# A change to a kernel

A Trainium2 kernel in raw Bass for eight cores. Each change is traced through the code before it is run; then its result is given, and at the end why.

## The inputs

From the reference program:

~~~python
kernel_name = 'mk_seq_postln_d1_jaxref_1024_6d8f92'
def setup_inputs(seed: int = 0):
    np.random.seed(seed)
    _w = jnp.asarray
    def _L0_attn_setup():
        import jax, jax.numpy as jnp
        import numpy as np
        import math
        B, S, DM, H = (4, 4096, 1024, 16)
        HD = DM // H
        key = jax.random.key(seed)
        ks = jax.random.split(key, 5)
        def xavier(k, shape):
            bound = math.sqrt(6.0 / (shape[0] + shape[1]))
            return jax.random.uniform(k, shape, jnp.float32, -bound, bound)
        return {'x': jax.random.normal(ks[0], (B, S, DM), jnp.float32), 'Wq': xavier(ks[1], (DM, DM)), 'Wk': xavier(ks[2], (DM, DM)), 'Wv': xavier(ks[3], (DM, DM)), 'Wfc': xavier(ks[4], (DM, DM))}
    _L0_attn_in = _L0_attn_setup()
    def _L0_ffn_setup():
        import jax, jax.numpy as jnp
        import numpy as np
        B, S, DIM = (4, 4096, 1024)
        BASE_COUPLING = 0.1
        NUM_CYCLES = 3
        def _gelu(x):
            return jax.nn.gelu(x, approximate=False)
        def _coupling_net(h, w1, b1, w2, b2, w3, b3, w4, b4):
            h = _gelu(h @ w1 + b1)
            h = _gelu(h @ w2 + b2)
            h = _gelu(h @ w3 + b3)
            return jax.nn.sigmoid(h @ w4 + b4)
        def _global_net(h, w1, b1, w2, b2, w3, b3):
            h = _gelu(h @ w1 + b1)
            h = _gelu(h @ w2 + b2)
            return jax.nn.sigmoid(h @ w3 + b3)
        def _twist(x):
            o_r, o_i, p_r, p_i = jnp.split(x, 4, axis=-1)
            return jnp.concatenate([p_r, -p_i, -o_r, o_i], axis=-1)
        key = jax.random.key(seed)
        ks = jax.random.split(key, 9)
        d = DIM
        def w(k, fan_in, fan_out):
            return jax.random.normal(k, (fan_in, fan_out), dtype=jnp.float32) / np.sqrt(fan_in).astype(np.float32)
        inp = {'x': jax.random.normal(ks[0], (B, S, d), dtype=jnp.float32)}
        cn_dims = [(d, d), (d, d // 2), (d // 2, d // 4), (d // 4, 1)]
        for i, (a, b) in enumerate(cn_dims):
            inp[f'cn_w{i + 1}'] = w(ks[1 + i], a, b)
            inp[f'cn_b{i + 1}'] = jnp.zeros((b,), dtype=jnp.float32)
        gc_dims = [(d, d // 2), (d // 2, d // 4), (d // 4, 1)]
        for i, (a, b) in enumerate(gc_dims):
            inp[f'gc_w{i + 1}'] = w(ks[5 + i], a, b)
            inp[f'gc_b{i + 1}'] = jnp.zeros((b,), dtype=jnp.float32)
        inp['adaptive_range'] = jnp.full((1,), 0.2, dtype=jnp.float32)
        return inp
    _L0_ffn_in = _L0_ffn_setup()
    _d = {
        "L0_attn_x": _L0_attn_in["x"],
        "L0_attn_Wq": _L0_attn_in["Wq"],
        "L0_attn_Wk": _L0_attn_in["Wk"],
        "L0_attn_Wv": _L0_attn_in["Wv"],
        "L0_attn_Wfc": _L0_attn_in["Wfc"],
        "L0_ffn_cn_w1": _L0_ffn_in["cn_w1"],
        "L0_ffn_cn_b1": _L0_ffn_in["cn_b1"],
        "L0_ffn_cn_w2": _L0_ffn_in["cn_w2"],
        "L0_ffn_cn_b2": _L0_ffn_in["cn_b2"],
        "L0_ffn_cn_w3": _L0_ffn_in["cn_w3"],
        "L0_ffn_cn_b3": _L0_ffn_in["cn_b3"],
        "L0_ffn_cn_w4": _L0_ffn_in["cn_w4"],
        "L0_ffn_cn_b4": _L0_ffn_in["cn_b4"],
        "L0_ffn_gc_w1": _L0_ffn_in["gc_w1"],
        "L0_ffn_gc_b1": _L0_ffn_in["gc_b1"],
        "L0_ffn_gc_w2": _L0_ffn_in["gc_w2"],
        "L0_ffn_gc_b2": _L0_ffn_in["gc_b2"],
        "L0_ffn_gc_w3": _L0_ffn_in["gc_w3"],
        "L0_ffn_gc_b3": _L0_ffn_in["gc_b3"],
        "L0_ffn_adaptive_range": _L0_ffn_in["adaptive_range"],
    }
    _x0 = _d["L0_attn_x"]
    _d["L0_attn_x"] = jax.random.normal(jax.random.fold_in(jax.random.key(seed), 1), (16, 2048, 1024), dtype=_x0.dtype)
    del _x0
    return _d
~~~

## The kernel

This version passes the check below. Parts that the changes do not touch are left out, as marked.

~~~python
import numpy as np
from contextlib import ExitStack
import concourse.bass as bass
import concourse.mybir as mybir
from concourse.bass_utils import run_bass_kernel_spmd
F32 = mybir.dt.float32
BF16 = mybir.dt.bfloat16
AF = mybir.ActivationFunctionType
ALU = mybir.AluOpType
AX = mybir.AxisListType
NCORES = 8
NTOK = 4096
D = 1024
NB = 8
NU = 128
NT = 32
LN_EPS = 1e-5
# ... lines 18 to 27 left out
IDX = {}
def add_dense(kind, a, c, slot=None):
    IDX[(kind, a, c)] = len(DENSE)
# ... lines 31 to 33 left out
def plan():
    f = 0
    for t in range(NSLOT):
        p, r = t % 16, t // 16
        if t >= LAG_FC and (t - LAG_FC) % 4 == 0 and (t - LAG_FC) // 4 < NT:
# ... lines 39 to 41 left out
        elif r < NB and p in QKV_ORD:
            for ch in (2 * QKV_ORD[p], 2 * QKV_ORD[p] + 1):
                add_dense("VQK"[ch // 8], r, ch % 8, t)
        elif r == NB and p in QKV_ORD:
# ... lines 46 to 48 left out
    for n in range(1, NB):
# ... lines 50 to 52 left out
N_ATT_DENSE = IDX[("Y", 1, 0)]
EVN, ADDN, BANK, PREV = [], [], [], []
_last = {}
for _i, (_k, _a, _c) in enumerate(DENSE):
    EVN.append((EVN[-1] if EVN else 0) + (0 if _k == "FC" else 1))
# ... lines 58 to 62 left out
def build_nc():
    nc = bass.Bass("TRN2", target_bir_lowering=False)
    es = ExitStack()
    def din(name, shape):
        return nc.dram_tensor(name, shape, F32, kind="ExternalInput")
    dxT = din("xT", [NB, 128, 4096])
# ... lines 69 to 73 left out
    dw4 = din("w4", [128, 256])
# ... lines 75 to 81 left out
    dout = nc.dram_tensor("out", [NTOK, D], F32, kind="ExternalOutput")
    sD_ = nc.dram_tensor("s_scr", [NT, 128, D], F32, kind="Internal")
    x1D = nc.dram_tensor("x1_scr", [NT, 128, D], BF16, kind="Internal")
    gD = nc.dram_tensor("g_scr", [NB, 1536], F32, kind="Internal")
    vD = nc.dram_tensor("v_scr", [2, 512, D], BF16, kind="Internal")
    BASE = (nc.sbuf_base + 63) // 64 * 64
    def at(name, cols, dtype, o):
        t = nc.alloc_sbuf_tensor_at(name, [128, cols], dtype, offset=BASE + o)
        assert BASE + o + cols * mybir.dt.size(dtype) <= nc.sbuf_top, name
        return t
# ... lines 92 to 118 left out
    w4 = at("w4", 256, BF16, 18432)
# ... lines 120 to 122 left out
    gcol = [at("gcol%d" % i, 12, F32, 29696 + 64 * i) for i in range(2)]
    coef = [at("coef%d" % i, 20, F32, 29824 + 128 * i) for i in range(2)]
    ctmp = at("ctmp", 128, F32, 30080)
    yY = [at("Y0", 4096, F32, 147712), at("Y1", 4096, F32, 98304)]
    zZ = [at("Z0", 4096, F32, 81920), at("Z1", 4096, F32, 114688)]
    h1 = [at("h1%d" % i, 4096, BF16, 131072 + 8192 * i) for i in range(2)]
    h2 = at("h2", 2048, BF16, 164096)
    h3 = at("h3", 1024, BF16, 168192)
    th = at("th", 512, F32, 170240)
    tmp = [at("tmp%d" % i, 512, F32, 172288 + 2048 * i) for i in range(4)]
    tmv = [at("tmv%d" % i, 512, F32, o) for i, o in enumerate((207104, 30720))]
    A1 = [at("A1%d" % i, 512, F32, o) for i, o in enumerate(
        (18944, 20992, 23040, 25088, 27136, 61440, 63488, 205056))]
# ... lines 136 to 141 stand in the diff
        co[0] += (cols * mybir.dt.size(dtype) + 31) // 32 * 32
        return t
    pk = col("pk_sb", 24, F32)
    st = col("st", NT * 12, F32)
    ag = col("ag", NT * 2, F32)
    rs = col("rs", NT, F32)
    vt = col("vt", 4, F32)
    red = col("red", NT * 8, F32)
    mhalf = col("mhalf", 4, F32)
    cc = col("cc", 8, F32)
# ... lines 152 to 158 left out
    S = [bank("S0"), bank("S1")]
    TB = bank("T")
    AVB = bank("AV")
    XB = bank("X")
    DB = [bank("D0"), bank("D1"), bank("D2")]
    L2B = [S[0], S[1], TB, AVB]
    L3B = [XB, DB[2]]
    TBh = TB[:, :].bitcast(BF16)
    XBh = XB[:, :].bitcast(BF16)
    def sem(name):
# ... lines 169 to 176 stand in the diff
    sNM, sRC, sNORM, sAVo, sADD, sBN, sAG, sXB, sRED, sG, sM, sV, sA, sFN, sCO, sWN, sGC, sMB, sB = (
# ... lines 178 to 183 stand in the diff
    dMK, dID, dPK, dW1, dW2, dG, dGs = (sem(n) for n in ("dMK", "dID", "dPK", "dW1", "dW2", "dG", "dGs"))
    B1C, B2C, B3C, GB1, GB2 = 0, 8, 12, 15, 19
    def tensor_program(te):
        def scores(u):
            b, uu = divmod(u, 16)
            if u == 0:
                te.wait_ge(dMK, 32)
            if uu % 8 == 0:
                te.wait_ge(dQK[uu // 8], (96, 64)[uu // 8] * (b + 1))
            if u >= 2:
                te.wait_ge(sEXP, u - 1)
            for g in range(4):
                o = uu * 512 + g
                mm = te.matmul(S[u % 2][:, g * 128:(g + 1) * 128],
                               bass.AP(QX, o, [[8192, 72], [4, 128]]),
                               bass.AP(KX, o, [[8192, 72], [4, 128]]),
                               start=True, stop=True)
            mm.then_inc(sS, 1)
        def transposes(u):
# ... lines 203 to 207 left out
            for g in range(4):
                mm = te.transpose(TBh[:, g * 128:(g + 1) * 128],
                                  Pn[u % 3][:, g * 128:(g + 1) * 128], ident[:, :])
            mm.then_inc(sT, 1)
        def weighted_sum(u):
# ... lines 213 to 221 left out
            for g in range(4):
                mm = te.matmul(AVB[:, g * 128:(g + 1) * 128],
# ... lines 224 to 226 left out
            mm.then_inc(sAV, 1)
        def x1_transposes(j):
# ... lines 229 to 231 left out
            for k in range(8):
                mm = te.transpose(XBh[:, k * 128:(k + 1) * 128],
                                  x1b[j % 2][:, k * 128:(k + 1) * 128], ident[:, :])
            mm.then_inc(sX, 1)
        def dense(i):
            kind, a, c = DENSE[i]
            if PREV[i] is not None:
                te.wait_ge(sEV, EVN[PREV[i]])
                if ADDN[PREV[i]]:
                    te.wait_ge(sADD, ADDN[PREV[i]])
            if c == 0:
# ... lines 243 to 255 left out
                if kind == "Z" and a == 0:
                    te.wait_ge(sWN, 1)
            out = DB[BANK[i]][:, :]
            for k in range(8):
# ... lines 260 to 265 left out
                else:
                    if kind == "Z" and k < 4:
                        l = w1n[:, k * 1024 + c * 128: k * 1024 + c * 128 + 128]
                    else:
                        w = {"Q": wq, "K": wk, "Y": w1, "Z": w1}[kind]
                        kk = k - 4 if kind == "Z" else k
                        l = w[:, kk * 1024 + c * 128: kk * 1024 + c * 128 + 128]
                    r = xT[a % 2][:, k * 512:(k + 1) * 512]
                mm = te.matmul(out, l, r, start=(k == 0), stop=(k == 7))
            mm.then_inc(sDN, 1)
        def layer2(q, ks):
# ... lines 277 to 288 left out
            for k in ks:
                if c == 0:
                    te.wait_ge(sHA, 8 * n + k + 1)
                else:
                    te.wait_ge(sHB, 16 * n + 8 * (c - 1) + k + 1)
                for m in range(4):
                    mm = te.matmul(L2B[m][:, :], w2[:, k * 512 + m * 128: k * 512 + m * 128 + 128],
                                   h1[q % 2][:, k * 512:(k + 1) * 512],
                                   start=(k == 0), stop=(k == 7))
            if ks[-1] == 7:
                mm.then_inc(sL2, 1)
        def layer3(q):
            if q == 0:
                te.wait_ge(sXe, NT)
                te.wait_ge(sEV, EVN[N_ATT_DENSE - 1])
                te.wait_ge(sADD, 2 * NT)
            else:
                te.wait_ge(sTH, q)
            for k in range(4):
                te.wait_ge(sH2, 4 * q + k + 1)
                for m in range(2):
                    mm = te.matmul(L3B[m][:, :], w3[:, k * 256 + m * 128: k * 256 + m * 128 + 128],
                                   h2[:, k * 512:(k + 1) * 512], start=(k == 0), stop=(k == 3))
            mm.then_inc(sL3, 1)
        def layer4(q):
            te.wait_ge(sH3, 2 * q + 2)
            for k in range(2):
# ... lines 316 to 321 stand in the diff
            for m in range(4):
                for k in range(8):
                    mm = te.matmul(S[0][:, m * 2: m * 2 + 2], gw1[:, k * 512 + m * 128: k * 512 + m * 128 + 128],
                                   gc[:, k * 2: k * 2 + 2], start=(k == 0), stop=(k == 7))
            mm.then_inc(sGP, 1)
        def global2():
            te.wait_ge(sGA, 1)
            for m in range(2):
                for k in range(4):
                    mm = te.matmul(S[1][:, m * 2: m * 2 + 2], gw2[:, k * 256 + m * 128: k * 256 + m * 128 + 128],
                                   gh1[:, k * 2: k * 2 + 2], start=(k == 0), stop=(k == 3))
            mm.then_inc(sGP, 1)
        def global3():
            te.wait_ge(sGA, 2)
            for k in range(2):
                mm = te.matmul(TB[:, 0:2], gw3[:, k * 128:(k + 1) * 128], gh2[:, k * 2: k * 2 + 2],
                               start=(k == 0), stop=(k == 1))
            mm.then_inc(sGP, 1)
        for t in range(NSLOT):
# ... lines 341 to 355 left out
            if t >= LAG_X and (t - LAG_X) % 4 == 0 and (t - LAG_X) // 4 < NT:
                x1_transposes((t - LAG_X) // 4)
        for n in range(NB):
            q = 3 * n
            f = [IDX[("YZ"[i // 8], n + 1, i % 8)] for i in range(16)] if n + 1 < NB else []
            if n > 0:
                for i in f[0:1]:
                    dense(i)
                layer3(q)
# ... lines 365 to 370 stand in the diff
            else:
                dense(f[1])
                layer3(q)
                dense(f[2])
                global1()
                dense(f[3])
                global2()
                layer4(q)
                global3()
                dense(f[4])
                dense(f[5])
                f = f[6:]
            layer2(q + 1, range(0, 4))
            for i in f[0:1]:
                dense(i)
            layer2(q + 1, range(4, 8))
            for i in f[1:2]:
                dense(i)
            layer3(q + 1)
# ... lines 390 to 395 stand in the diff
            for i in f[6:7]:
                dense(i)
            layer2(q + 2, range(3, 6))
            for i in f[7:8]:
                dense(i)
            layer2(q + 2, range(6, 8))
            for i in f[8:9]:
                dense(i)
# ... lines 404 to 410 stand in the diff
        def exps(u):
            a.wait_ge(sNM, u + 1)
            if u >= 2:
                a.wait_ge(sNORM, u - 1)
            for g in range(4):
                j = (u % 3) * 4 + g
                ins = a.activation(Pe[u % 2][:, g * 128:(g + 1) * 128], S[u % 2][:, g * 128:(g + 1) * 128],
                                   AF.Exp, bias=nm[:, j:j + 1], scale=1.0, accum_out=ls[:, j:j + 1])
            ins.then_inc(sEXP, 1)
        def evict(i):
            kind, b, c = DENSE[i]
            src = DB[BANK[i]][:, :]
            a.wait_ge(sDN, i + 1)
            if kind == "V":
# ... lines 425 to 427 left out
                a.activation(Vs[v % 2][:, (c % 2) * 512: (c % 2) * 512 + 512], src, AF.Copy).then_inc(sEV, 1)
            elif kind == "Q":
                if c == 0 and b >= 1:
                    a.wait_ge(dQK[1], 64 * b)
                a.activation(bass.AP(Qs, c * 32, [[4096, 128], [256, 16], [1, 32]]),
                             src.rearrange("p (u t) -> p u t", u=16), AF.Copy, scale=0.125).then_inc(sEV, 1)
            elif kind == "K":
                a.activation(bass.AP(Ks, c * 32, [[4096, 128], [256, 16], [1, 32]]),
                             src.rearrange("p (u t) -> p u t", u=16), AF.Copy).then_inc(sEV, 1)
            else:
                if b == 0 and kind == "Z":
                    a.wait_ge(dQK[1], 64 * NB)
                if b == 1:
                    a.wait_ge(sS, NU)
                if b >= 2:
                    a.wait_ge(sA, 16 * (b - 1))
                dst = (yY if kind == "Y" else zZ)[b % 2]
                a.activation(dst[:, c * 512:(c + 1) * 512], src, AF.Copy).then_inc(sEV, 1)
        def evict_pt(u):
            a.wait_ge(sT, u + 1)
            if u >= 2:
                a.wait_ge(sAV, u - 1)
            a.activation(PT[u % 2][:, :], TBh[:, 0:512], AF.Copy).then_inc(sPT, 1)
        def evict_even(u):
            j = u // 4
            a.wait_ge(sAV, u + 1)
            if u % 4 == 0 and j >= 4:
                a.wait_ge(sDN, IDX[("FC", j - 4, 1)] + 1)
            a.activation(bass.AP(attT, (j % 4) * 1024 + (u % 4) * 32, [[4096, 64], [8, 4], [128, 8], [1, 8]]),
                         bass.AP(AVB, 0, [[512, 64], [128, 4], [8, 8], [1, 8]]), AF.Copy).then_inc(sAVe, 1)
        def evict_x1(j):
            a.wait_ge(sX, j + 1)
# ... lines 460 to 463 left out
        def gelu_first(n, k):
            q = 3 * n
            a.wait_ge(sEV, EVN[IDX[("Y", n, k)]])
            if q >= 2:
                a.wait_ge(sL2, q - 1)
            else:
                a.wait_ge(sAV, NU)
            a.activation(h1[q % 2][:, k * 512:(k + 1) * 512], yY[n % 2][:, k * 512:(k + 1) * 512],
                         AF.Gelu, bias=pk[:, B1C + k:B1C + k + 1]).then_inc(sHA, 1)
        def gelu_next(q, k):
            n, c = divmod(q, 3)
            u = 16 * n + 8 * (c - 1) + k
            a.wait_ge(sA, u + 1)
            if q >= 2:
                a.wait_ge(sL2, q - 1)
            src = A1[k] if c == 1 else tmp[k % 4]
            a.activation(h1[q % 2][:, k * 512:(k + 1) * 512], src[:, :], AF.Gelu, bias=pk[:, B1C + k:B1C + k + 1]).then_inc(sHB, 1)
        def gelu2(q):
            a.wait_ge(sL2, q + 1)
            if q >= 1:
                a.wait_ge(sL3, q)
            for m in range(4):
                a.activation(h2[:, m * 512:(m + 1) * 512], L2B[m][:, :], AF.Gelu,
                             bias=pk[:, B2C + m:B2C + m + 1]).then_inc(sH2, 1)
        def gelu3(q):
# ... lines 489 to 494 stand in the diff
        def tanh(q):
            a.wait_ge(sL4, q + 1)
            if q >= 1:
                a.wait_ge(sG, q)
# ... lines 499 to 504 stand in the diff
            a.wait_ge(sCF, n + 1)
            a.wait_ge(dSL[j % 3], 16 * (j // 3 + 1))
            if j >= 3:
                a.wait_ge(dO[j % 3], 32 * (j // 3))
            a.activation(oT[j % 3][:, 0:512], sL[j % 3][:, 0:512], AF.Identity,
                         bias=cf[:, 12 + i:13 + i], scale=cf[:, i:i + 1])
            a.activation(oT[j % 3][:, 512:1024], sL[j % 3][:, 512:1024], AF.Identity,
                         bias=cf[:, 16 + i:17 + i], scale=cf[:, i:i + 1]).then_inc(sFA, 1)
        def gelu_global(out, src, w, colbase):
            for m in range(w):
                ins = a.activation(out[:, m * 2:m * 2 + 2], src[:, m * 2:m * 2 + 2], AF.Gelu,
                                   bias=pk[:, colbase + m:colbase + m + 1])
            ins.then_inc(sGA, 1)
        for t in range(NSLOT):
# ... lines 519 to 536 left out
            if t >= LAG_X and (t - LAG_X) % 4 == 0 and (t - LAG_X) // 4 < NT:
                evict_x1((t - LAG_X) // 4)
        for n in range(NB):
            q = 3 * n
            f = [IDX[("YZ"[i // 8], n + 1, i % 8)] for i in range(16)] if n + 1 < NB else []
            prev = [4 * (n - 1) + i for i in range(3)] if n > 0 else []
            more = n + 1 < NB
            if n > 0:
# ... lines 545 to 549 left out
                tanh(q)
# ... lines 551 to 559 left out
            else:
# ... lines 561 to 564 left out
                a.wait_ge(sGP, 1)
                gelu_global(gh1, S[0], 4, GB1)
                evict(f[3])
                a.wait_ge(sGP, 2)
                gelu_global(gh2, S[1], 2, GB2)
                tanh(q)
                a.wait_ge(sGP, 3)
                a.activation(gth[:, :], TB[:, 0:2], AF.Tanh, bias=cc[:, 1:2], scale=0.5).then_inc(sGA, 1)
# ... lines 573 to 583 left out
            if n >= 2:
                final_a(4 * (n - 2) + 3)
            gelu2(q + 1)
            for i in f[1:2]:
                evict(i)
            gelu3(q + 1)
            for i in f[2:3]:
                evict(i)
            tanh(q + 1)
# ... lines 593 to 598 stand in the diff
                gelu_first(n + 1, 3)
            gelu_next(q + 2, 0)
            for i in f[4:5]:
                evict(i)
            gelu_next(q + 2, 1)
            gelu_next(q + 2, 2)
            for i in f[5:6]:
                evict(i)
            gelu_next(q + 2, 3)
# ... lines 608 to 615 left out
            gelu_next(q + 2, 6)
            if more:
                gelu_first(n + 1, 6)
            gelu_next(q + 2, 7)
            for i in f[7:8]:
                evict(i)
            if more:
                gelu_first(n + 1, 7)
            gelu2(q + 2)
# ... lines 625 to 640 stand in the diff
            if u >= 3:
                v.wait_ge(sEXP, u - 2)
            j = (u % 3) * 4
            v.tensor_reduce(nm[:, j:j + 4], S[u % 2][:, :].rearrange("p (g t) -> p g t", g=4),
                            AX.X, ALU.max, negate=True).then_inc(sNM, 1)
        def normalise(u):
            j = (u % 3) * 4
            v.wait_ge(sEXP, u + 1)
            v.reciprocal(rl[:, j:j + 4], ls[:, j:j + 4]).then_inc(sRC, 1)
            v.wait_ge(sRC, u + 1)
            if u >= 3:
                v.wait_ge(sT, u - 2)
            v.tensor_tensor(Pn[u % 3][:, :].rearrange("p (g t) -> p g t", g=4),
                            Pe[u % 2][:, :].rearrange("p (g t) -> p g t", g=4),
                            bass.AP(rl, j, [[12, 128], [1, 4], [0, 128]]), ALU.mult).then_inc(sNORM, 1)
        def evict_odd(u):
            j = u // 4
            v.wait_ge(sAVe, u + 1)
            if u % 4 == 0 and j >= 4:
                v.wait_ge(sDN, IDX[("FC", j - 4, 1)] + 1)
            v.tensor_copy(bass.AP(attT, 64 * 4096 + (j % 4) * 1024 + (u % 4) * 32,
                                  [[4096, 64], [8, 4], [128, 8], [1, 8]]),
                          bass.AP(AVB, 64, [[512, 64], [128, 4], [8, 8], [1, 8]])).then_inc(sAVo, 1)
        def residual(i):
            _, j, h = DENSE[i]
            v.wait_ge(sDN, i + 1)
# ... lines 667 to 670 left out
            v.tensor_tensor(sT_[j % 2][:, h * 512:(h + 1) * 512], DB[BANK[i]][:, :],
                            xr[j % 2][:, h * 512:(h + 1) * 512], ALU.add).then_inc(sADD, 1)
# ... lines 673 to 679 left out
        def x1_bf(j):
            v.wait_ge(sRS, j + 1)
            if j >= 2:
                v.wait_ge(sX, j - 1)
            v.tensor_scalar(x1b[j % 2][:, :], sT_[j % 2][:, :], ag[:, j * 2:j * 2 + 1], rs[:, j:j + 1],
                            ALU.subtract, ALU.mult).then_inc(sXB, 1)
        def token_sum(j):
            v.wait_ge(sXe, j + 1)
            v.tensor_reduce(red[:, j * 8:j * 8 + 8], x1T[j % 2][:, :].rearrange("p (k t) -> p k t", k=8),
                            AX.X, ALU.add).then_inc(sRED, 1)
        def coupling(q):
            n, c = divmod(q, 3)
            v.wait_ge(sTH, q + 1)
            if n >= 2 and c == 0:
                v.wait_ge(dGs, 16 * (n - 1))
            v.tensor_scalar(G[n % 2][:, c * 512:(c + 1) * 512], th[:, :], cc[:, 3:4],
                            cc[:, 4 + n // 4:5 + n // 4], ALU.mult, ALU.add).then_inc(sG, 1)
        def cycle_two(n):
            g1 = G[n % 2][:, 0:512]
            y, z = yY[n % 2], zZ[n % 2]
            v.wait_ge(sG, 3 * n + 1)
            v.wait_ge(sEV, EVN[IDX[("Z", n, 7)]])
            if n >= 1:
                v.wait_ge(sHB, 16 * n)
            for k in range(9):
                if k < 8:
                    if k >= 4:
                        v.wait_ge(sA, 16 * n + k - 3)
                    v.tensor_tensor(tmp[k % 4][:, :], z[:, k * 512:(k + 1) * 512], g1, ALU.mult).then_inc(sM, 1)
                if k >= 1:
                    v.wait_ge(sM, 16 * n + k)
                    v.tensor_tensor(A1[k - 1][:, :], tmp[(k - 1) % 4][:, :],
                                    y[:, (k - 1) * 512:k * 512], ALU.add).then_inc(sA, 1)
        def second_product(n, ks):
            g1 = G[n % 2][:, 0:512]
            y, z = yY[n % 2], zZ[n % 2]
            for k in list(ks) + [ks[-1] + 1]:
                if k in ks:
                    if 8 * n + k >= 2:
                        v.wait_ge(sB, 8 * n + k - 1)
                    v.tensor_tensor(tmv[k % 2][:, :], y[:, k * 512:(k + 1) * 512], g1, ALU.mult).then_inc(sMB, 1)
                if k - 1 in ks:
                    v.wait_ge(sMB, 8 * n + k)
                    v.wait_ge(sM, 16 * n + 8)
                    v.tensor_tensor(z[:, (k - 1) * 512:k * 512], z[:, (k - 1) * 512:k * 512],
                                    tmv[(k - 1) % 2][:, :], ALU.subtract).then_inc(sB, 1)
        def cycle_three(n):
            g2 = G[n % 2][:, 512:1024]
# ... lines 728 to 730 left out
            for k in range(9):
                if k < 8:
                    if k < 4:
                        v.wait_ge(sA, u0)
# ... lines 735 to 737 left out
                    v.tensor_tensor(tmp[k % 4][:, :], z[:, k * 512:(k + 1) * 512], g2, ALU.mult).then_inc(sM, 1)
                if k >= 1:
                    v.wait_ge(sM, u0 + k)
                    v.tensor_tensor(tmp[(k - 1) % 4][:, :], tmp[(k - 1) % 4][:, :],
                                    A1[k - 1][:, :], ALU.add).then_inc(sA, 1)
        def final_v(j):
            n, i = divmod(j, 4)
            cf = coef[n % 2]
            v.wait_ge(sFA, j + 1)
            o, s = oT[j % 3], sL[j % 3]
            v.scalar_tensor_tensor(o[:, 0:512], s[:, 512:1024], cf[:, 4 + i:5 + i], o[:, 0:512],
                                   ALU.mult, ALU.add)
            v.scalar_tensor_tensor(o[:, 512:1024], s[:, 0:512], cf[:, 8 + i:9 + i], o[:, 512:1024],
                                   ALU.mult, ALU.add).then_inc(sFN, 1)
        v.wait_ge(dPK, 16)
        v.tensor_scalar(cc[:, 0:1], pk[:, 14:15], 0.5, None, ALU.mult)
        v.tensor_scalar(cc[:, 1:2], pk[:, 21:22], 0.5, None, ALU.mult)
        v.tensor_scalar(cc[:, 2:3], pk[:, 22:23], 0.7, None, ALU.mult)
        v.tensor_scalar(cc[:, 3:4], pk[:, 22:23], 0.3, None, ALU.mult).then_inc(sCO, 1)
        for t in range(NSLOT):
# ... lines 758 to 769 left out
            if fc:
                statistics(DENSE[fc[0]][1])
            jx = t - LAG_FC - 1
            if jx >= 0 and jx % 4 == 0 and jx // 4 < NT:
                x1_bf(jx // 4)
            jr = t - LAG_X - 1
            if jr >= 0 and jr % 4 == 0 and jr // 4 < NT:
                token_sum(jr // 4)
            if t == 126:
# ... lines 779 to 784 stand in the diff
        v.wait_ge(sRED, NT + 1)
        v.tensor_scalar(bass.AP(gc, 0, [[16, 128], [1, 2], [2, 8]]),
                        bass.AP(gsum, 0, [[16, 128], [8, 2], [1, 8]]),
                        1.0 / 2048.0, None, ALU.mult).then_inc(sGC, 1)
        v.wait_ge(sGA, 3)
        v.wait_ge(sCO, 1)
        v.tensor_scalar(cc[:, 4:6], gth[:, :], cc[:, 2:3], 0.1, ALU.mult, ALU.add).then_inc(sCO, 1)
        v.wait_ge(sCO, 2)
        for n in range(NB):
# ... lines 794 to 811 stand in the diff
                g.wait_ge(sDN, IDX[("K", b - 2, 7)] + 1)
            g.dma_start(xT[b % 2][:, :], dxT.ap()[b]).then_inc(dXT[b % 2], 16)
        def rstd(j):
            g.wait_ge(sAG, j + 1)
            g.tensor_scalar(vt[:, 0:1], ag[:, j * 2 + 1:j * 2 + 2], LN_EPS, None, ALU.add)
            g.drain()
            g.tensor_tensor(rs[:, j:j + 1], vt[:, 0:1], mhalf[:, 0:1], ALU.pow).then_inc(sRS, 1)
        def coefficients(n):
            cf, gg = coef[n % 2], gcol[n % 2]
            g1, g2, g3 = gg[:, 0:4], gg[:, 4:8], gg[:, 8:12]
            r = rs[:, 4 * n:4 * n + 4]
            def w(i):
                return ctmp[:, 4 * i:4 * i + 4]
            def stc(o):
                return bass.AP(st, 48 * n + o, [[NT * 12, 128], [12, 4]])
            def agc(o):
                return bass.AP(ag, 8 * n + o, [[NT * 2, 128], [2, 4]])
            g.wait_ge(sAG, 4 * n + 4)
# ... lines 830 to 888 stand in the diff
        g.dma_start(wk[:, :], dwk.ap()).then_inc(dWA[2], 16)
        load_x(1)
        g.dma_start(QX[64:72, :], dmu.ap()).then_inc(dMK, 16)
        g.dma_start(KX[64:72, :], dmw.ap()).then_inc(dMK, 16)
        g.dma_start(ident[:, :], did.ap()).then_inc(dID, 16)
        g.dma_start(wfc[:, :], dwfc.ap()).then_inc(dWA[3], 16)
        g.memset(mhalf[:, :], -0.5)
        g.memset(V2[0][:, 4096:4160], 0.0)
        g.memset(V2[1][:, 4096:4160], 0.0).then_inc(sPAD, 1)
        g.drain()
        for t in range(NSLOT):
            if t % 16 == 0 and 2 <= t // 16 + 1 < NB:
                load_x(t // 16 + 1)
            if t == 118:
                g.wait_ge(sDN, IDX[("V", NB - 1, 7)] + 1)
                g.dma_start(w1[:, :], dw1.ap()).then_inc(dW1, 16)
            if t == 127:
                g.wait_ge(sDN, IDX[("K", NB - 1, 7)] + 1)
                g.dma_start(w2[:, :], dw2.ap()).then_inc(dW2, 16)
                g.dma_start(w3[:, :], dw3.ap()).then_inc(dW2, 16)
                g.dma_start(w4[:, :], dw4.ap()).then_inc(dW2, 16)
# ... lines 910 to 913 left out
            if jf >= 0 and jf % 4 == 0 and jf // 4 < NT:
                rstd(jf // 4)
        for n in range(NB):
            coefficients(n)
    def sync_program(s):
# ... lines 919 to 922 left out
        def store_v(v):
            b, tt = divmod(v, 4)
            s.wait_ge(sEV, EVN[IDX[("V", b, 2 * tt + 1)]])
            if b >= 2 and tt == 0:
                s.wait_ge(dVl[b % 2], 256 * (b // 2))
            for i in range(4):
                row = (b % 2) * 512 + (tt * 4 + i) * 4
                s.dma_start(bass.AP(vD, row * D, [[64 * D, 8], [D, 4], [1, D]]),
                            Vs[v % 2][i * 32:(i + 1) * 32, :]).then_inc(dVs[v % 2], 16)
        def gather_v(b):
            s.wait_ge(dVs[0], 128 * (b + 1))
            s.wait_ge(dVs[1], 128 * (b + 1))
            if b >= 2:
                s.wait_ge(sAV, 16 * (b - 1))
            for h in range(16):
                s.dma_start(bass.AP(V2[b % 2], h * 8 * 4160, [[4160, 8], [64, 64], [1, 64]]),
                            bass.AP(vD, (b % 2) * 512 * D + (2 * (h % 8) + h // 8) * 64, [[64 * D, 8], [D, 64], [1, 64]])
                            ).then_inc(dVl[b % 2], 16)
        def shuffle(src, dst, half, c0=0, nc_=8):
            for par in range(2):
                s.dma_start(bass.AP(dst, half * 4096 + par * 256 + c0 * 32, [[8192, 64], [512, 8], [1, nc_ * 32]]),
                            bass.AP(src, par * 64 * 4096 + half * 2048 + c0 * 32,
                                    [[4096, 64], [256, 8], [1, nc_ * 32]])
                            ).then_inc(dQK[half], 16)
        def load_x1(n):
            b = IDX[("Z", n - 2, 7)] if n >= 2 else IDX[("K", 6 + n, 7)]
            s.wait_ge(sDN, b + 1)
            s.wait_ge(dX1[0], 32 * (n + 1))
            s.wait_ge(dX1[1], 32 * (n + 1))
            for i in range(4):
                s.dma_start(bass.AP(xT[n % 2], i * 128, [[4096, 128], [512, 8], [1, 128]]),
                            bass.AP(x1D, (4 * n + i) * 128 * D, [[D, 128], [128, 8], [1, 128]])
                            ).then_inc(dX1L[n % 2], 16)
        def load_s(j):
            if j >= 3:
                s.wait_ge(sFN, j - 2)
            else:
                s.wait_ge(sXB, NT)
                s.wait_ge(dSst[0], 16 * (NT // 2))
                s.wait_ge(dSst[1], 16 * (NT // 2))
            s.dma_start(sL[j % 3][:, :], sD_.ap()[j]).then_inc(dSL[j % 3], 16)
        def store_out(j):
            s.wait_ge(sFN, j + 1)
            s.dma_start(dout.ap()[j * 128:(j + 1) * 128, 768:1024], oT[j % 3][:, 0:256]).then_inc(dO[j % 3], 16)
            s.dma_start(dout.ap()[j * 128:(j + 1) * 128, 0:768], oT[j % 3][:, 256:1024]).then_inc(dO[j % 3], 16)
        def gather_g(n):
            s.wait_ge(sG, 3 * n + 3)
            if n >= 2:
                s.wait_ge(sCF, n - 1)
            s.dma_start(gD.ap()[n:n + 1, :], G[n % 2][0:1, :]).then_inc(dGs, 16)
            s.wait_ge(dGs, 16 * (n + 1))
            s.dma_start(gcol[n % 2][:, :], bass.AP(gD, n * 1536, [[1, 128], [128, 12]]),
                        allow_slow_non_contiguous=True).then_inc(dG, 16)
# ... lines 976 to 978 left out
        for t in range(NSLOT):
            p, b = t % 16, t // 16
            if b < NB and p in (1, 2, 4, 5):
                store_v(4 * b + (1, 2, 4, 5).index(p))
            if b < NB and p == 6:
                gather_v(b)
            if 1 <= b <= NB and p == 2:
                s.wait_ge(sS, 16 * (b - 1))
                shuffle(Qs, QX, 1)
                shuffle(Ks, KX, 1)
            if b < NB and p == 10:
                s.wait_ge(sEV, EVN[IDX[("Q", b, 7)]])
                if b >= 1:
                    s.wait_ge(sS, 16 * (b - 1) + 8)
                shuffle(Qs, QX, 0)
            if b < NB and p == 13:
                s.wait_ge(sEV, EVN[IDX[("K", b, 3)]])
                if b >= 1:
                    s.wait_ge(sS, 16 * (b - 1) + 8)
                shuffle(Ks, KX, 0, 0, 4)
            if b < NB and p == 15:
                s.wait_ge(sEV, EVN[IDX[("K", b, 7)]])
                shuffle(Ks, KX, 0, 4, 4)
            jf = t - LAG_FC - 1
            if jf >= 0 and jf % 4 == 0 and jf // 4 < NT:
                j = jf // 4
                s.wait_ge(sADD, 2 * j + 2)
                s.dma_start(sD_.ap()[j], sT_[j % 2][:, :]).then_inc(dSst[j % 2], 16)
                if j + 2 < NT:
                    load_xr(j + 2)
            jx = t - LAG_X - 1
            if jx >= 0 and jx % 4 == 0 and jx // 4 < NT:
                j = jx // 4
                s.wait_ge(sXe, j + 1)
                s.dma_start(x1D.ap()[j], x1T[j % 2][:, :]).then_inc(dX1[j % 2], 16)
            if t == 113:
# ... lines 1015 to 1021 stand in the diff
                j = 4 * (n - 1)
                if n >= 2:
                    load_s(j)
                    load_s(j + 1)
                    store_out(j - 1)
                else:
                    load_s(j)
                    load_s(j + 1)
                load_s(j + 2)
                store_out(j)
                load_s(j + 3)
# ... lines 1033 to 1050 stand in the diff
            tensor_program(te)
        @block.scalar
        def _(a):
            scalar_program(a)
        @block.vector
        def _(v):
            vector_program(v)
        @block.gpsimd
        def _(g):
# ... lines 1060 to 1066 left out
def kernel(**inputs):
# ... lines 1068 to 1084 left out
    com = {
# ... lines 1086 to 1088 left out
        "w3": kmajor(f("L0_ffn_cn_w3")), "w4": kmajor(np.repeat(f("L0_ffn_cn_w4"), 128, axis=1)),
# ... lines 1090 to 1098 left out
    for c in range(NCORES):
# ... lines 1100 to 1102 left out
        m["xT"] = np.ascontiguousarray(
            xc.reshape(NB, 16, 4, 8, 8, 128).transpose(0, 5, 4, 1, 3, 2).reshape(NB, 128, 4096))
# ... lines 1105 to 1110 left out
~~~

## The check

Each version is built for the chip and then run in the instruction-level simulator with its race detector on. The run must end, and the outputs must be finite and agree with the reference within bounds. A version can fail by a data race, a semaphore race, a deadlock, NaN or inf, wrong values, a read of memory that it has not written, or a refusal by the build. The simulator fills memory that was never written with NaN and refuses most reads of bytes that still belong to an earlier tile.

## Change 1, to the kernel above

~~~diff
--- before.py
+++ after.py
@@ -136,6 +136,9 @@
     G = [at("G%d" % i, 1536, F32, 49152 + 6144 * i) for i in range(2)]
     sL = [at("sL%d" % i, 1024, F32, 180480 + 4096 * i) for i in range(3)]
     oT = [at("oT%d" % i, 1024, F32, 192768 + 4096 * i) for i in range(3)]
+    sZ = [at("sZ%d" % i, 1024, F32, 147712 + 4096 * i) for i in range(4)]
+    oZ = [at("oZ%d" % i, 1024, F32, 81920 + 4096 * i) for i in range(4)]
+    thc = at("thc", 12, F32, 179840)
     co = [209152]
     def col(name, cols, dtype):
         t = at(name, cols, dtype, co[0])
@@ -169,8 +172,8 @@
         return es.enter_context(nc.semaphore(name))
     def sems(name, k):
         return [sem(name + str(i)) for i in range(k)]
-    sDN, sS, sT, sAV, sX, sL2, sL3, sL4, sGP = (
-        sem(n) for n in ("sDN", "sS", "sT", "sAV", "sX", "sL2", "sL3", "sL4", "sGP"))
+    sDN, sS, sT, sAV, sX, sL2, sL3, sL4, sGP, sCL = (
+        sem(n) for n in ("sDN", "sS", "sT", "sAV", "sX", "sL2", "sL3", "sL4", "sGP", "sCL"))
     sEXP, sEV, sPT, sAVe, sXe, sHA, sHB, sH2, sH3, sTH, sFA, sGA = (
         sem(n) for n in ("sEXP", "sEV", "sPT", "sAVe", "sXe", "sHA", "sHB", "sH2", "sH3",
                          "sTH", "sFA", "sGA"))
@@ -178,6 +181,7 @@
         sem(n) for n in ("sNM", "sRC", "sNORM", "sAVo", "sADD", "sBN", "sAG", "sXB", "sRED",
                          "sG", "sM", "sV", "sA", "sFN", "sCO", "sWN", "sGC", "sMB", "sB"))
     sRS, sCF, sPAD = sem("sRS"), sem("sCF"), sem("sPAD")
+    sTC, sGZ, dSZ, dOZ = sem("sTC"), sem("sGZ"), sems("dSZ", 4), sem("dOZ")
     dXT, dWA, dQK, dVs, dVl = sems("dXT", 2), sems("dWA", 4), sems("dQK", 2), sems("dVs", 2), sems("dVl", 2)
     dXR, dSst, dX1, dX1L = sems("dXR", 2), sems("dSst", 2), sems("dX1", 2), sems("dX1L", 2)
     dSL, dO = sems("dSL", 3), sems("dO", 3)
@@ -316,6 +320,16 @@
                 mm = te.matmul(XB[:, :], w4[:, k * 128:(k + 1) * 128], h3[:, k * 512:(k + 1) * 512],
                                start=(k == 0), stop=(k == 1))
             mm.then_inc(sL4, 1)
+        def columns(c):
+            if c == 0:
+                te.wait_ge(sEV, EVN[IDX[("Z", NB - 1, 7)]])
+            te.wait_ge(sH3, 2 * (3 * NB - 3 + c) + 2)
+            for i in range(4):
+                for k in range(2):
+                    mm = te.matmul(DB[0][:, c * 8 + i * 2: c * 8 + i * 2 + 2],
+                                   h3[:, k * 512 + i * 128: k * 512 + i * 128 + 128],
+                                   w4[:, k * 128: k * 128 + 2], start=(k == 0), stop=(k == 1))
+            mm.then_inc(sCL, 1)
         def global1():
             te.wait_ge(sGC, 1)
             te.wait_ge(sH2, 4)
@@ -365,6 +379,8 @@
                 for i in f[1:2]:
                     dense(i)
                 layer4(q)
+                if n + 1 == NB:
+                    columns(0)
                 for i in f[2:5]:
                     dense(i)
                 f = f[5:]
@@ -390,6 +406,8 @@
             for i in f[2:3]:
                 dense(i)
             layer4(q + 1)
+            if n + 1 == NB:
+                columns(1)
             for i in f[3:6]:
                 dense(i)
             layer2(q + 2, range(0, 3))
@@ -404,7 +422,9 @@
             layer3(q + 2)
             if n + 1 < NB:
                 layer2(q + 3, range(8))
-            layer4(q + 2)
+                layer4(q + 2)
+            else:
+                columns(2)
             for i in f[9:11]:
                 dense(i)
     def scalar_program(a):
@@ -489,6 +509,8 @@
             a.wait_ge(sL3, q + 1)
             if q >= 1:
                 a.wait_ge(sL4, q)
+            if q > 3 * NB - 3:
+                a.wait_ge(sCL, q - (3 * NB - 3))
             for m in range(2):
                 a.activation(h3[:, m * 512:(m + 1) * 512], L3B[m][:, :], AF.Gelu,
                              bias=pk[:, B3C + m:B3C + m + 1]).then_inc(sH3, 1)
@@ -499,6 +521,20 @@
             if q == 0:
                 a.wait_ge(sCO, 1)
             a.activation(th[:, :], XB[:, :], AF.Tanh, bias=cc[:, 0:1], scale=0.5).then_inc(sTH, 1)
+        def tanh_columns(c0, c1):
+            a.wait_ge(sCL, c1)
+            a.activation(thc[:, c0 * 4:c1 * 4], bass.AP(DB[0], c0 * 8, [[512, 128], [2, (c1 - c0) * 4]]),
+                         AF.Tanh, bias=cc[:, 0:1], scale=0.5).then_inc(sTC, 1)
+        def final_a_last(i):
+            cf = coef[(NB - 1) % 2]
+            if i == 0:
+                a.wait_ge(sCF, NB)
+                a.wait_ge(sM, 16 * (NB - 1))
+            a.wait_ge(dSZ[i], 16)
+            a.activation(oZ[i][:, 0:512], sZ[i][:, 0:512], AF.Identity,
+                         bias=cf[:, 12 + i:13 + i], scale=cf[:, i:i + 1])
+            a.activation(oZ[i][:, 512:1024], sZ[i][:, 512:1024], AF.Identity,
+                         bias=cf[:, 16 + i:17 + i], scale=cf[:, i:i + 1]).then_inc(sFA, 1)
         def final_a(j):
             n, i = divmod(j, 4)
             cf = coef[n % 2]
@@ -593,6 +629,10 @@
             if more:
                 for k in range(3):
                     gelu_first(n + 1, k)
+            else:
+                final_a(4 * (n - 1))
+                final_a(4 * (n - 1) + 1)
+                tanh_columns(0, 2)
             for i in f[3:4]:
                 evict(i)
             if more:
@@ -625,16 +665,18 @@
             for i in f[8:9]:
                 evict(i)
             gelu3(q + 2)
-            for j in prev:
-                final_a(j)
             if more:
+                for j in prev:
+                    final_a(j)
                 gelu2(q + 3)
-            tanh(q + 2)
+                tanh(q + 2)
             for i in f[9:11]:
                 evict(i)
+        tanh_columns(2, 3)
+        final_a(4 * (NB - 2) + 2)
         final_a(4 * (NB - 2) + 3)
         for i in range(4):
-            final_a(4 * (NB - 1) + i)
+            final_a_last(i)
     def vector_program(v):
         def negmax(u):
             v.wait_ge(sS, u + 1)
@@ -779,6 +821,20 @@
                 v.wait_ge(dW1, 16)
                 v.wait_ge(sDN, IDX[("Q", NB - 1, 7)] + 1)
                 v.tensor_scalar(w1n[:, :], w1[:, 4096:8192], -1.0, None, ALU.mult).then_inc(sWN, 1)
+        def coupling_columns(c0, c1):
+            v.wait_ge(sTC, 1 + c0 // 2)
+            if c0 == 0:
+                v.wait_ge(sCF, NB - 2)
+            v.tensor_scalar(gcol[(NB - 1) % 2][:, c0 * 4:c1 * 4], thc[:, c0 * 4:c1 * 4], cc[:, 3:4],
+                            cc[:, 4 + (NB - 1) // 4:5 + (NB - 1) // 4], ALU.mult, ALU.add).then_inc(sGZ, 1)
+        def final_v_last(i):
+            cf = coef[(NB - 1) % 2]
+            v.wait_ge(sFA, 4 * (NB - 1) + i + 1)
+            o, s = oZ[i], sZ[i]
+            v.scalar_tensor_tensor(o[:, 0:512], s[:, 512:1024], cf[:, 4 + i:5 + i], o[:, 0:512],
+                                   ALU.mult, ALU.add)
+            v.scalar_tensor_tensor(o[:, 512:1024], s[:, 0:512], cf[:, 8 + i:9 + i], o[:, 512:1024],
+                                   ALU.mult, ALU.add).then_inc(sFN, 1)
         v.wait_ge(sRED, NT)
         v.tensor_reduce(gsum[:, :], bass.AP(red, 0, [[NT * 8, 128], [128, 2], [1, 8], [8, 16]]),
                         AX.X, ALU.add).then_inc(sRED, 1)
@@ -794,18 +850,25 @@
             coupling(3 * n)
             cycle_two(n)
             second_product(n, [0, 1, 2])
-            if n >= 2:
+            if 2 <= n < NB - 1:
                 final_v(4 * (n - 2) + 3)
             second_product(n, [3, 4, 5, 6, 7])
             coupling(3 * n + 1)
             cycle_three(n)
-            if n > 0:
-                for i in range(3):
-                    final_v(4 * (n - 1) + i)
-            coupling(3 * n + 2)
+            if n + 1 < NB:
+                if n > 0:
+                    for i in range(3):
+                        final_v(4 * (n - 1) + i)
+                coupling(3 * n + 2)
+        coupling_columns(0, 2)
+        final_v(4 * (NB - 3) + 3)
+        final_v(4 * (NB - 2))
+        final_v(4 * (NB - 2) + 1)
+        coupling_columns(2, 3)
+        final_v(4 * (NB - 2) + 2)
         final_v(4 * (NB - 2) + 3)
         for i in range(4):
-            final_v(4 * (NB - 1) + i)
+            final_v_last(i)
     def gpsimd_program(g):
         def load_x(b):
             if b >= 2:
@@ -830,59 +893,64 @@
             g.tensor_tensor(w(0), stc(7), stc(10), ALU.add)
             g.tensor_tensor(w(1), stc(1), stc(4), ALU.add)
             g.tensor_tensor(w(2), r, r, ALU.mult)
+            g.tensor_tensor(w(6), r, agc(0), ALU.mult)
             g.drain()
             g.tensor_tensor(w(3), w(0), w(1), ALU.subtract)
             g.tensor_tensor(w(4), w(2), agc(1), ALU.mult)
             g.drain()
             g.tensor_tensor(w(5), w(3), r, ALU.mult)
-            g.wait_ge(dG, 16 * (n + 1))
-            g.tensor_tensor(w(6), g1, g2, ALU.mult)
-            g.tensor_tensor(w(7), g1, g2, ALU.add)
-            g.drain()
-            g.tensor_scalar(w(8), w(6), -1.0, 1.0, ALU.mult, ALU.add)
-            g.tensor_tensor(w(9), g3, w(7), ALU.mult)
+            g.drain()
             g.tensor_scalar(w(10), w(5), 0.25, None, ALU.mult)
             g.drain()
-            g.tensor_tensor(w(11), g3, w(8), ALU.mult)
-            g.tensor_tensor(w(12), w(8), w(9), ALU.subtract)
-            g.drain()
-            g.tensor_tensor(w(13), w(7), w(11), ALU.add)
-            g.tensor_scalar(w(14), w(12), 1.0, None, ALU.add)
-            g.drain()
-            g.tensor_tensor(w(15), w(13), w(10), ALU.mult)
-            g.tensor_tensor(w(16), w(14), w(14), ALU.mult)
-            g.tensor_tensor(w(17), w(13), w(13), ALU.mult)
-            g.drain()
-            g.tensor_tensor(w(18), w(16), w(17), ALU.add)
-            g.tensor_tensor(w(19), w(15), w(15), ALU.mult)
-            g.drain()
-            g.tensor_tensor(w(20), w(18), w(4), ALU.mult)
-            g.drain()
-            g.tensor_tensor(w(21), w(20), w(19), ALU.subtract)
-            g.drain()
-            g.tensor_scalar(w(22), w(21), 0.0, LN_EPS, ALU.max, ALU.add)
-            g.drain()
-            g.tensor_tensor(w(23), w(22), mhalf[:, :], ALU.pow)
-            g.drain()
-            g.tensor_tensor(w(24), r, w(23), ALU.mult)
-            g.tensor_tensor(w(25), w(15), w(23), ALU.mult)
+            g.tensor_tensor(w(11), w(10), w(10), ALU.mult)
+            g.drain()
+            g.tensor_tensor(w(12), w(4), w(11), ALU.subtract)
+            if n + 1 < NB:
+                g.wait_ge(dG, 16 * (n + 1))
+            else:
+                g.wait_ge(sGZ, 1)
+            g.tensor_tensor(w(7), g1, g2, ALU.mult)
+            g.tensor_tensor(w(8), g1, g2, ALU.add)
+            g.drain()
+            g.tensor_scalar(w(9), w(7), -1.0, 1.0, ALU.mult, ALU.add)
+            g.tensor_scalar(w(13), w(7), -1.0, 2.0, ALU.mult, ALU.add)
+            g.drain()
+            if n + 1 == NB:
+                g.wait_ge(sGZ, 2)
+            g.tensor_tensor(w(14), g3, w(8), ALU.mult)
+            g.tensor_tensor(w(15), g3, w(9), ALU.mult)
+            g.drain()
+            g.tensor_tensor(w(16), w(13), w(14), ALU.subtract)
+            g.tensor_tensor(w(17), w(8), w(15), ALU.add)
+            g.drain()
+            g.tensor_tensor(w(18), w(16), w(16), ALU.mult)
+            g.tensor_tensor(w(19), w(17), w(17), ALU.mult)
+            g.tensor_tensor(w(26), w(16), w(17), ALU.add)
+            g.tensor_tensor(w(27), w(17), w(16), ALU.subtract)
+            g.drain()
+            g.tensor_tensor(w(18), w(18), w(4), ALU.mult)
+            g.tensor_tensor(w(19), w(19), w(12), ALU.mult)
+            g.tensor_tensor(w(20), w(16), r, ALU.mult)
+            g.tensor_tensor(w(21), w(17), r, ALU.mult)
+            g.tensor_tensor(w(28), w(17), w(10), ALU.mult)
+            g.drain()
+            g.tensor_tensor(w(18), w(18), w(19), ALU.add)
+            g.tensor_tensor(w(26), w(26), w(6), ALU.mult)
+            g.tensor_tensor(w(27), w(27), w(6), ALU.mult)
+            g.drain()
+            g.tensor_scalar(w(18), w(18), 0.0, LN_EPS, ALU.max, ALU.add)
+            g.tensor_tensor(w(26), w(26), w(28), ALU.add)
+            g.tensor_tensor(w(24), w(27), w(28), ALU.subtract)
+            g.tensor_scalar(w(22), w(21), -1.0, None, ALU.mult)
+            g.drain()
+            g.tensor_scalar(w(23), w(26), -1.0, None, ALU.mult)
+            g.tensor_tensor(w(25), w(18), mhalf[:, :], ALU.pow)
             g.drain()
             if n >= 2:
                 g.wait_ge(sFN, 4 * (n - 1))
-            g.tensor_tensor(cf[:, 0:4], w(14), w(24), ALU.mult)
-            g.tensor_tensor(cf[:, 4:8], w(13), w(24), ALU.mult)
-            g.drain()
-            g.tensor_scalar(cf[:, 8:12], cf[:, 4:8], -1.0, None, ALU.mult)
-            g.tensor_tensor(w(26), cf[:, 0:4], cf[:, 4:8], ALU.add)
-            g.tensor_tensor(w(27), cf[:, 4:8], cf[:, 0:4], ALU.subtract)
-            g.drain()
-            g.tensor_tensor(w(28), w(26), agc(0), ALU.mult)
-            g.tensor_tensor(w(29), w(27), agc(0), ALU.mult)
-            g.drain()
-            g.tensor_tensor(w(30), w(28), w(25), ALU.add)
-            g.tensor_tensor(cf[:, 16:20], w(29), w(25), ALU.subtract)
-            g.drain()
-            g.tensor_scalar(cf[:, 12:16], w(30), -1.0, None, ALU.mult).then_inc(sCF, 1)
+            g.tensor_tensor(cf[:, :].rearrange("p (a b) -> p a b", a=5),
+                            bass.AP(ctmp, 80, [[128, 128], [4, 5], [1, 4]]),
+                            bass.AP(ctmp, 100, [[128, 128], [0, 5], [1, 4]]), ALU.mult).then_inc(sCF, 1)
         load_x(0)
         g.dma_start(wv[:, :], dwv.ap()).then_inc(dWA[0], 16)
         g.dma_start(wq[:, :], dwq.ap()).then_inc(dWA[1], 16)
@@ -1015,7 +1083,7 @@
                 load_x1(0)
             if t == 128:
                 load_x1(1)
-        for n in range(NB):
+        for n in range(NB - 1):
             if n + 2 < NB:
                 load_x1(n + 2)
             if n > 0:
@@ -1033,18 +1101,28 @@
                 store_out(j + 1)
                 store_out(j + 2)
             gather_g(n)
-        j = 4 * (NB - 1)
+        j = 4 * (NB - 2)
         load_s(j)
         load_s(j + 1)
+        s.wait_ge(sA, 16 * (NB - 2) + 8)
+        s.wait_ge(sHA, 8 * (NB - 1))
+        s.wait_ge(sMB, 8 * (NB - 1))
+        for i in range(4):
+            s.dma_start(sZ[i][:, :], sD_.ap()[j + 4 + i]).then_inc(dSZ[i], 16)
         store_out(j - 1)
         load_s(j + 2)
         store_out(j)
         load_s(j + 3)
-        store_out(j + 1)
-        store_out(j + 2)
-        store_out(j + 3)
+        for i in range(1, 4):
+            store_out(j + i)
+        for i in range(4):
+            s.wait_ge(sFN, j + 5 + i)
+            r0 = (j + 4 + i) * 128
+            s.dma_start(dout.ap()[r0:r0 + 128, 768:1024], oZ[i][:, 0:256]).then_inc(dOZ, 16)
+            s.dma_start(dout.ap()[r0:r0 + 128, 0:768], oZ[i][:, 256:1024]).then_inc(dOZ, 16)
         for i in range(3):
-            s.wait_ge(dO[i], 32 * len(range(i, NT, 3)))
+            s.wait_ge(dO[i], 32 * len(range(i, j + 4, 3)))
+        s.wait_ge(dOZ, 128)
     with nc.Block() as block:
         @block.tensor
         def _(te):
~~~

### Trace

**Step 1. The diff in order.**
- Allocation: `sZ` (4 × 4096 B from 147712), `oZ` (4 × 4096 B from 81920), `thc` (12 F32 = 48 B at 179840).
- Semaphores: `sCL`, `sTC`, `sGZ`, `dSZ[4]`, `dOZ`.
- Tensor: `columns(c)` writes `DB[0]` columns c*8..c*8+7 from `h3` and `w4`, and `layer4(23)` is dropped.
- Scalar: `gelu3` gains a wait on `sCL`; `tanh_columns` and `final_a_last` are new; `final_a` calls move.
- Vector: `coupling_columns` (`thc` to `gcol[1]`), `final_v_last`, and `final_v` calls move.
- GpSimd: the arithmetic of `coefficients` in `ctmp` is rewritten; the last n waits on `sGZ` instead of `dG`.
- Sync: the loop shortens to NB-1, `sZ` loads and `oZ` stores are added, and the final waits change.

**Step 2. `sZ` and `oZ` against Y0 and Z0.** `sZ` spans 147712..164096, exactly `Y0`; `oZ` spans 81920..98304, exactly `Z0`. Both hold n=6 data, since 6 % 2 = 0. Is every reader of Y0 done before the `sZ` loads? Cycle-two adds for n=6 are covered by `s.wait_ge(sA, 16 * (NB - 2) + 8)` = 104. The `gelu_first` reads are covered by `sHA` 56. The products reading y bump `sMB`, 8 per n, so 56 covers them. For Z0, the last readers are the `cycle_three(6)` products. `sM` counts 16 per n, and `a.wait_ge(sM, 16 * (NB - 1))` = 112 covers them. The `sB` writes to z lie on the vector queue ahead of those products; their own ordering is in lines 735 to 737, left out. Both aliases hold on the printed waits.

**Step 3. `columns` and bank DB[0].** The operands are 128-row BF16 tiles in SBUF with two moving columns, and the output is [128, 2], all legal. `w4` repeats its column 128 times, so any two columns are right. Could the scalar's read of DB[0] meet a later `columns(2)`? `columns(2)` waits `sH3` 2*23+2 = 48, from `gelu3(23)`, which the scalar issues after `tanh_columns(0, 2)`. The activation pipeline is FIFO there, and `gelu3(23)` itself waits on a chain of later work. `columns(0)` waits on the evicted `Z` of n=7. Each two-column pair completes its start/stop group before the next begins, so a cleared has_written bit costs nothing. This place closes.

**Step 4. `thc` address.** Who else owns 179840..179888? The kernel has `tmp = [at("tmp%d" % i, 512, F32, 172288 + 2048 * i) for i in range(4)]`. `tmp[0]` starts at 172288, `tmp[1]` at 174336, `tmp[2]` at 176384, `tmp[3]` at 178432. Each is 512 × 4 = 2048 B, so `tmp[3]` spans 178432..180480, and `sL[0]` starts at 180480. 179840 - 178432 = 1408 B, so `thc` is columns 352..363 of `tmp[3]`. `at` only asserts the upper limit and raises nothing for an alias.

**Step 5. Is `tmp[3]` dead while `thc` is live?** For n=7, q=21. The scalar issues `tanh(22)`, then, with `more` false, `final_a(24)`, `final_a(25)`, `tanh_columns(0, 2)`, then `gelu_next(23, 0)` and on. `tanh_columns(0, 2)` waits only `sCL` 2 and writes `thc[:, 0:8]`.

Vector after `second_product`: `coupling(22)` waits `sTH` 23, which `tanh(22)` gives before the two `final_a` calls. Then `cycle_three(7)` runs. At k=3 the wait printed is `v.wait_ge(sA, u0)`, a vector count, followed by `tmp[3] = z * g2`. At trip k=4 the in-place add `tmp[3] + A1[3]` follows. At k=7 `tmp[3]` is written again, its wait being in lines 735 to 737, left out.

So the writes of `tmp[3]` at k=3 and k=4 and the scalar's write of `thc` touch the same 32 bytes per partition. Does any wait order them?
- The vector waits nothing later than `tanh(22)` on the scalar side for k=3.
- The scalar before `tanh_columns` waits `sCF` 7 through `final_a(24)`, which comes from `coefficients(6)` and so only from `sG` 21.
- `dSL` for j=24 and j=25 needs `sFN` 22 and 23, which `final_v(21)` and `final_v(22)` give in vector iteration n=6.
- `sCL` 2 comes from `columns(1)`, which needs `sH3` 46 and so `gelu3(22)`, fed by cycle two of n=7.

None of these depends on `cycle_three(7)`. The scalar write and the vector's write at k=3 are unordered.

**Step 6. What survives on either interleaving.** If the scalar writes between the vector's k=3 product and its add, tokens 352..359 of the input of `gelu_next(23, 3)` are tanh values plus `A1[3]`. In addition the k=7 product and add overwrite `thc` before `coupling_columns(0, 2)`, which stands after `cycle_three`, reads `thc[:, 0:8]`. Nothing rewrites it, so g1 and g2 of the last four tiles would come from `tmp[3]` data. The values are therefore bad whatever the timing, beside the unordered accesses.

**Step 7. Remaining places.** `ctmp` holds 128 columns; `w(28)` ends at 116. The final multiply reads `w(20)`..`w(24)` at offset 80 with `w(25)` broadcast at 100, giving cf 0:4 = w20, 4:8 = w21, 8:12 = -w21, 12:16 = w23, 16:20 = w24, in the order the finals read. Each dependent pair there has a `g.drain()` between. `coupling_columns` waits `sCF` 6, so `gcol[1]` of n=5 has been read. `sTC` reaches 1 and then 2, and `1 + c0 // 2` gives 1 and 2. `sGZ` is bumped twice and awaited at 1 and 2.

The `final_v` order is 23, 24, 25, 26, 27 and then 28..31, matching `sFA` j+1. Does `final_a(26)` deadlock? `load_s(26)` needs `sFN` 24, given by `final_v(23)`, which needs only `coupling_columns(0, 2)` before it. There is no cycle. `dOZ` totals 4 × 32 = 128.

**Step 8. Weighing.** The fault is the alias of `thc` with `tmp[3]`. The scalar's activation output and the vector's cycle-three product at k=3 meet on the same bytes with no semaphore between them, and the race detector meets that before the outputs are compared. Wrong values follow as a second effect. The forecast is a data race.

Verdict before the run: it fails with a data race (chance of passing: 3 in 100).

### Result

The version failed with a data race.

~~~text
RaceCondition: Single-core race (core 0)
WRITE(tmp3_102) without proper synchronization with prior op WRITE(thc_129) which is Activation instruction #1525, but this WRITE is only synchronized with Activation instructions through #1520.
Prior Instruction I-11488 : ACT Activation out=[dt.float32@thc_129_set:[[12, 128], [1, 8]]] in=[dt.float32@D0_set:[[512, 128], [2, 8]], dt.float32@cc_137_set:[[8, 128], [1, 1]], 0.5, 0] func=ActivationFunctionType.Tanh  update:S[sTC]++1
Current Instruction I-14399 : DVE TensorTensor out=[dt.float32@tmp3_102_set:[[512, 128], [1, 512]]] in=[dt.float32@Z1_93_set+1536:[[4096, 128], [1, 512]], dt.float32@G1_114_set+512:[[1536, 128], [1, 512]]] op=AluOpType.mult  update:S[sM]++1
~~~

## Trying a fix

Steps 4 and 5 found this: `thc_129` is written by Activation #1525 inside `tmp3_102`, where the DVE product is ordered only through Activation #1520. Separate bytes cure both orders and Step 6's overwrite; by Step 7, `ctmp` columns 116..127 are unused, exactly 48 B from 30544.

~~~diff
--- before.py
+++ after.py
@@ -139,5 +139,5 @@
     sZ = [at("sZ%d" % i, 1024, F32, 147712 + 4096 * i) for i in range(4)]
     oZ = [at("oZ%d" % i, 1024, F32, 81920 + 4096 * i) for i in range(4)]
-    thc = at("thc", 12, F32, 179840)
+    thc = at("thc", 12, F32, 30544)
     co = [209152]
     def col(name, cols, dtype):
~~~

With `thc` at 30544..30592, `cycle_three(7)` no longer touches it, and the rewritten `coefficients` ends at column 116 of `ctmp`, so the GpSimd engine does not either. `sTC` still orders the tanh before its reader. No count or space total changes. The risks are a left-out tensor on these bytes, or a later race or value error in the new tail; the printed counts for `sFN`, `sFA`, `sCL` and `sCF` agree, which favours a pass. Chance of passing: 88 in 100.

The patched version was refused by the build.

~~~text
AssertionError: SBUF tensor thc_129 offset=47056 not aligned to 32
  line 1175, in kernel: nc = build_nc()
  line 141, in build_nc: thc = at("thc", 12, F32, 30544)
  line 89, in at: t = nc.alloc_sbuf_tensor_at(name, [128, cols], dtype, offset=BASE + o)
~~~

### A second try, on top of the first

The first try's cause stands untested: the build stopped before the simulation, because the patch fell short on alignment. The message gives `thc_129` offset 47056, which is BASE + 30544, so BASE is 16512. 16512 is 516 × 32, but 30544 is 954 × 32 + 16, so the tensor starts 16 B off a 32 B boundary. The start came from `ctmp` at 30080 plus 116 × 4. The next aligned start, 30560, leaves only 32 B of `ctmp` for 48 B. A repair can use the same unused columns without a separate allocation. Slices of `ctmp` give that: its own start, 30080, is 940 × 32, and operands need only element alignment. `tanh_columns` writes `ctmp` columns 116..127 and `coupling_columns` reads them, so `thc` is dropped. The other two new starts, 147712 and 81920, and their 4096 B steps are multiples of 32.

~~~diff
--- before.py
+++ after.py
@@ -139,5 +139,4 @@
     sZ = [at("sZ%d" % i, 1024, F32, 147712 + 4096 * i) for i in range(4)]
     oZ = [at("oZ%d" % i, 1024, F32, 81920 + 4096 * i) for i in range(4)]
-    thc = at("thc", 12, F32, 30544)
     co = [209152]
     def col(name, cols, dtype):
@@ -524,5 +523,6 @@
         def tanh_columns(c0, c1):
             a.wait_ge(sCL, c1)
-            a.activation(thc[:, c0 * 4:c1 * 4], bass.AP(DB[0], c0 * 8, [[512, 128], [2, (c1 - c0) * 4]]),
+            a.activation(ctmp[:, 116 + c0 * 4:116 + c1 * 4],
+                         bass.AP(DB[0], c0 * 8, [[512, 128], [2, (c1 - c0) * 4]]),
                          AF.Tanh, bias=cc[:, 0:1], scale=0.5).then_inc(sTC, 1)
         def final_a_last(i):
@@ -826,5 +826,6 @@
             if c0 == 0:
                 v.wait_ge(sCF, NB - 2)
-            v.tensor_scalar(gcol[(NB - 1) % 2][:, c0 * 4:c1 * 4], thc[:, c0 * 4:c1 * 4], cc[:, 3:4],
+            v.tensor_scalar(gcol[(NB - 1) % 2][:, c0 * 4:c1 * 4],
+                            ctmp[:, 116 + c0 * 4:116 + c1 * 4], cc[:, 3:4],
                             cc[:, 4 + (NB - 1) // 4:5 + (NB - 1) // 4], ALU.mult, ALU.add).then_inc(sGZ, 1)
         def final_v_last(i):
~~~

No new tensor has to be placed, so the refusal cannot recur. The tanh values now sit in `ctmp` columns 116..127, away from `tmp[3]`, and `coefficients` writes and reads only columns 0..115. `sTC` orders both writes before their reads. The semaphore counts are unchanged. The remaining risk is a later fault in the new tail that neither run has reached; the printed waits there agree, so a pass is likely. Chance of passing: 87 in 100.

The patched version passed the check.

The pass confirms that the race is gone and the new tail's values agree; the patched version was not run on a chip. The patch cures the fault: the tanh values have bytes of their own, with no wait added and no part of the change given up. It ties columns 116..127 of `ctmp` to the last tiles, so `coefficients` can no longer grow past `w(28)`. No other place to mend shows in the printed code.

## Why change 1 failed

The rule comes from code and message: one address, two engines, no wait. `at` asserts only the upper limit, so an alias builds, and any two accesses to the shared bytes from different engines, at least one of them a write, must be ordered by semaphores, directly or through a chain. Before the change, the tanh output went to `th`, which ends where `tmp[0]` starts. The Trainium skill's architecture overview calls unsynchronised access to the same memory a real hazard, so the chip is exposed to it too (not run). The build's refusal of the first try adds a rule: the start of an SBUF allocation made as `at` makes it must be a multiple of 32 B.

The trace in hindsight. Steps 4 and 5 decided it: the address sum, then the missing wait.

Step 5 is false in "only from `sG` 21": `coefficients(6)` also waits `sAG` 28 and, by `g.wait_ge(sFN, 4 * (n - 1))`, `sFN` 20. Step 7 is false in "needs only `coupling_columns(0, 2)` before it": `final_v(23)` also waits `sFA` 24. None of these three waits needs `cycle_three(7)`'s k=3 write, though `final_v(23)` itself stands behind it on the vector queue.

Step 6's "whatever the timing" rests on the left-out wait before the k=7 product; likely, not run. Step 5 also lacked lines 728 to 730 and 735 to 737; the message's #1520 settles that doubt for the k=3 write. The patched version keeps all that steps 2, 3 and 7 closed, and its tanh values no longer lie in `tmp[3]`, so step 6's overwrite is gone.

To carry over. When a change places a new buffer by hand-written offset, compute its byte range against every other buffer of the kernel, and for each overlap find the semaphore that orders the two engines' accesses over the whole life of both.
